# A change to a kernel

A Trainium2 kernel in raw Bass. Each change is traced through the code before it is run; then its result is given, and at the end why.

## The inputs

From the reference program:

~~~python
kernel_name = 'mk_conv_seq_d2_conv_nchw96_r2_7472c2'
~~~

The reference program's inputs, by name, type and shape:

~~~text
x: float32 [8, 48, 96, 96]
L0_conv_w_f: float32 [192, 96, 3, 3]
L0_conv_b_f: float32 [192]
L0_conv_w_b: float32 [192, 96, 3, 3]
L0_conv_b_b: float32 [192]
L0_conv_w_proj: float32 [48, 96]
L0_conv_gamma: float32 [48]
L0_conv_beta: float32 [48]
L1_conv_w_pw1: float32 [288, 48]
L1_conv_bn1_g: float32 [288]
L1_conv_bn1_b: float32 [288]
L1_conv_bn1_m: float32 [288]
L1_conv_bn1_v: float32 [288]
L1_conv_w_dw: float32 [288, 1, 3, 3]
L1_conv_bnd_g: float32 [288]
L1_conv_bnd_b: float32 [288]
L1_conv_bnd_m: float32 [288]
L1_conv_bnd_v: float32 [288]
L1_conv_w_pw2: float32 [48, 288]
L1_conv_bn2_g: float32 [48]
L1_conv_bn2_b: float32 [48]
L1_conv_bn2_m: float32 [48]
L1_conv_bn2_v: float32 [48]
L1_conv_w_mask: float32 [1, 48]
L1_conv_b_mask: float32 [1]
L1_conv_w_sal: float32 [288, 48]
L1_conv_b_sal: float32 [288]
~~~

## The kernel

This version passes the check below. Parts that the changes do not touch are left out, as marked.

~~~python
from contextlib import ExitStack
import numpy as np
import concourse.bass as bass
from concourse import mybir
# ... lines 5 to 10 stand in the diff
B, C, H, W = 8, 48, 96, 96
HB = B // 2
HC = 48
HID = 288
P = 128
LO, HI = 0, 64
PX = H * W
NH = HB * W
WP = W + 2
HG = 96
NG = HID // HG
TOPK = 144
EPS = 1e-5
S1, T1, TAP, SD, TD, W2, NPAR = 0, 1, 2, 11, 12, 13, 64
UNITS = 3
UC = 64
CH = 8
CPX = CH * W
NCH = H // CH
X1_PART = 16 * W
CONSTS = 3 * P + HG + 2 * UNITS * UC
ROW_B = B
P_IMAGES = (0, 4, 1, 5)
D_UNITS = (ROW_B, 2, 6, 3, 7)
D_IMAGES = D_UNITS[1:]
GROUPS = (0, 2, 1, 3)
W_A = 0
W_B = W_A + HB * P
W_DG = W_B + HB * 32
W_P2 = W_DG + len(P_IMAGES) * 9 * 64
W_D2 = W_P2 + len(P_IMAGES) * P
W_B2 = W_D2 + len(D_IMAGES) * 64
# ... lines 43 to 50 stand in the diff
def recurrence(nc, x_steps, w_gates, w_kinds, h_rows):
    STEPS = H
    SETS = 8
    FULL = B * WP
    XC = 16
    XR = C - XC
    KEEP = 40.0
    with ExitStack() as ctx:
        def sb(name, shape, dt=F32):
            return ctx.enter_context(nc.sbuf_tensor(name, shape, dt))
        def sem(name):
            return ctx.enter_context(nc.semaphore(name))
# ... lines 63 to 79 left out
        w_loaded = [sem(f"w_loaded{n}") for n in range(2)]
        w_clear, w_high_ready, w_part_ready, w_low_ready = (
            sem(n) for n in ("w_clear", "w_high_ready", "w_part_ready", "w_low_ready"))
        minus_loaded, kinds_loaded = sem("minus_loaded"), sem("kinds_loaded")
        raw_in = [sem(f"raw_in{e}") for e in range(2)]
        taps_in = [sem(f"taps_in{e}") for e in range(2)]
        last_in = [sem(f"last_in{e}") for e in range(2)]
        first_in = sem("first_in")
        next_in = [sem(f"next_in{e}") for e in range(2)]
        h_stored = [sem(f"h_stored{e}") for e in range(2)]
        dve_clear, pool_clear, cell_clear = sem("dve_clear"), sem("pool_clear"), sem("cell_clear")
# ... lines 91 to 100 left out
        block = ctx.enter_context(nc.Block())
# ... lines 102 to 357 left out
def projection(nc, h_rows, w_proj, y, stats):
    ROWS, BUFS = 2, 4
    TURN = ROWS * BUFS
    with ExitStack() as ctx:
        def sem(name):
            return ctx.enter_context(nc.semaphore(name))
        wp = ctx.enter_context(nc.sbuf_tensor("wp", [2 * HC, 64], F32))
        h_in = [ctx.enter_context(nc.sbuf_tensor(f"h_in{n}", [2 * HC, ROWS, B, W], F32)) for n in range(BUFS)]
        ps = ctx.enter_context(nc.psum_tensor("proj", [P, TURN, 512], F32))
# ... lines 367 to 369 left out
        block = ctx.enter_context(nc.Block())
        @block.sync
        def _(sp):
            for d in range(2):
                sp.dma_start(wp[HC * d:HC * d + HC], w_proj[HI * d:HI * d + HC]).then_inc(wp_loaded, 16)
            def body(i):
                for n in range(BUFS):
                    r = TURN * i + ROWS * n
                    at_least(sp, row_summed, r - TURN + ROWS)
                    sp.dma_start(h_in[n][:], h_rows[BUFS * i + n]).then_inc(h_loaded[n], 16)
            body(0)
            with sp.Fori(1, H // TURN) as i:
                body(i)
        @block.tensor
        def _(pe):
            pe.wait_ge(wp_loaded, 32)
            def body(i, first):
                for k in range(TURN):
                    if k % ROWS == 0:
                        pe.wait_ge(h_loaded[k // ROWS], 16 * i + 16)
                    at_least(pe, row_kept, TURN * (i - 1) + k + 1)
                    for half in range(2):
                        mm = nc.tensor.matmul(ps[64 * half:64 * half + 64, k, 0:NH], wp[:],
                                              h_in[k // ROWS][:, k % ROWS, HB * half:HB * half + HB, :],
                                              start=True, stop=True)
                    mm.then_inc(row_summed, 1)
            body(0, True)
            with pe.Fori(1, H // TURN) as i:
                body(i, False)
        @block.scalar
        def _(act):
            with act.Fori(0, H // TURN) as i:
                for k in range(TURN):
                    act.wait_ge(row_summed, TURN * i + k + 1)
                    nc.scalar.activation(y[:, :, bass.ds(TURN * i + k, 1), :],
                                         ps[:, k, 0:NH].rearrange("p (b r w) -> p b r w", b=HB, r=1),
                                         ACT.Identity).then_inc(row_kept, 1)
        @block.vector
        def _(dve):
            with dve.Fori(0, H // TURN) as i:
                for k in range(TURN):
                    dve.wait_ge(row_kept, TURN * i + k + 1)
# ... lines 412 to 422 stand in the diff
        def sem(name):
            return ctx.enter_context(nc.semaphore(name))
        pairing = sb("pairing", [P, P])
        nv = sb("nv", [P, 4, 8])
        half_stat = sb("half_stat", [P, 2])
        moments = sb("moments", [P, 2])
# ... lines 429 to 449 stand in the diff
                else:
# ... lines 451 to 461 stand in the diff
                act.wait_ge(x_gaps, i + 1)
                load(act, 1, i)
            act.wait_ge(step, 6)
            nc.scalar.activation(root[:], tmp[:], ACT.Sqrt).then_inc(rooted, 1)
            act.wait_ge(step, 13)
            for i in range(PARTS):
                if i + AHEAD < PARTS:
                    if i + AHEAD < BUFS:
                        act.wait_ge(x_gaps, i + AHEAD + 1)
# ... lines 471 to 477 stand in the diff
        def _(dve):
            for n in range(BUFS):
                nc.vector.memset(x_in[n][:], 0.0).then_inc(x_gaps, 1)
            count = [0]
            def then(ins):
                count[0] += 1
                ins.then_inc(step, 1)
                dve.wait_ge(step, count[0])
# ... lines 486 to 494 left out
            nc.vector.tensor_scalar(ratio[:, 0:1], half_stat[:, 0:1], half_stat[:, 0:1], -1.0, ALU.mult,
                                    ALU.mult).then_inc(x_gaps, 1)
# ... lines 497 to 501 left out
            then(nc.vector.tensor_tensor(ratio[:], ratio[:], tmp[:], ALU.mult))
            then(nc.vector.tensor_tensor(ratio[:], ratio[:], root[:], ALU.add))
            then(nc.vector.tensor_scalar(root[:], ratio[:], 0.5, None, ALU.mult))
            then(nc.vector.reciprocal(ratio[:], root[:]))
            then(nc.vector.tensor_tensor(folded[:, 0, :], ratio[:], nv[:, 1, :], ALU.mult))
# ... lines 507 to 521 stand in the diff
            return ctx.enter_context(nc.sbuf_tensor(name, shape, dt))
        def sem(name):
            return ctx.enter_context(nc.semaphore(name))
        ident, ones = cst[:, P:2 * P], cst[:, 2 * P:3 * P]
        before = cst[:, 3 * P:3 * P + HG]
        sal = sb("sal", [HG, NG, B])
        spread = [sb(f"spread{n}", [HG, NG, HG]) for n in range(2)]
        above = sb("above", [HG, NG, B])
# ... lines 530 to 539 stand in the diff
        marks = {}
        @block.sync
        def _(sp):
            for pair in range(HB):
                sp.dma_start(out_lanes[:, pair * PX:(pair + 1) * PX],
                             y[0:HI + C, pair].rearrange("p r w -> p (r w)")).then_inc(copied, 16)
        @block.vector
        def _(dve):
            def do(ins, wait=True):
                d[0] += 1
                ins.then_inc(dve_did, 1)
# ... lines 551 to 556 stand in the diff
            dve.wait_ge(act_did, NG)
            def spread_out(b):
                for g in range(NG):
                    do(nc.vector.tensor_scalar(spread[b % 2][:, g, :], ident[0:HG, 0:HG], sal[:, g, b:b + 1], None,
# ... lines 561 to 575 left out
            marks["chosen"] = d[0]
            dve.wait_ge(pe_did, marks_pe("places", 0))
# ... lines 578 to 583 stand in the diff
            act.wait_ge(pe_did, 1)
            for g in range(NG):
                nc.scalar.activation(sal[:, g, :], ps_s[0:HG, g, :], ACT.Sigmoid, bias=bs[:, g:g + 1],
                                     scale=1.0 / PX).then_inc(act_did, 1)
        @block.tensor
        def _(pe):
            def did(mm, name):
                mm.then_inc(pe_did, 1)
# ... lines 592 to 594 left out
            for g in range(NG):
                for half in range(2):
                    mm = nc.tensor.matmul(ps_s[0:HG, g, HB * half:HB * half + HB], ws[:, half, g, :], sums[:],
# ... lines 598 to 603 stand in the diff
                    pe.wait_ge(dve_did, marks["counted", b - 2])
                did(nc.tensor.matmul(ps_b[b % 2][0:HG, 0:HID], ones[0:HG, 0:HG], spread[b % 2][:], start=True, stop=True),
# ... lines 606 to 613 left out
            for g in range(NG):
                mm = nc.tensor.matmul(ps_t[0:HG, :], ones[0:HG, 0:HG], chosen[:, g, :], start=(g == 0), stop=(g == NG - 1))
# ... lines 616 to 623 left out
def gather(nc, q, cst, par, w1, place, folded, wt, packs, packs_stored, passes):
    with ExitStack() as ctx:
        def sb(name, shape, dt=F32):
            return ctx.enter_context(nc.sbuf_tensor(f"{name}{q}", shape, dt))
        def sem(name):
            return ctx.enter_context(nc.semaphore(f"{name}_{q}"))
        ident = cst[:, P:2 * P]
        at = 3 * P + HG + q * UNITS * UC
# ... lines 632 to 638 left out
        ps_q = [ctx.enter_context(nc.psum_tensor(f"ps_q{q}{n}", [P, 512], F32)) for n in range(2)]
        ps_b = ctx.enter_context(nc.psum_tensor(f"ps_tail{q}", [P, 512], F32))
        cleared, ranked, onehot_ready, gathered, w1_copied, copied, diagonal, last_copied = (
            sem(n) for n in ("cleared", "ranked", "onehot_ready", "gathered", "w1_copied", "copied", "diagonal", "last_copied"))
        block = ctx.enter_context(nc.Block())
# ... lines 644 to 652 left out
        def _(sp):
            def program():
                if q == 1:
                    sp.wait_ge(cleared, 1)
                    sp.wait_ge(w1_copied, B)
                    sp.wait_ge(diagonal, len(P_IMAGES))
                    sp.wait_ge(last_copied, 1)
                    sp.dma_start(packs, wt[:]).then_inc(packs_stored, 16)
            guarded(sp, program)
        @block.gpsimd
        def _(pool):
            def program():
                nc.gpsimd.memset(wt[:, W_B:W_B + HB * 32], 0.0)
                nc.gpsimd.memset(wt[:, W_P2:W_PRM], 0.0).then_inc(cleared, 1)
            guarded(pool, program)
# ... lines 668 to 704 left out
        def _(act):
            def program():
                act.wait_ge(cleared, 1)
                for b in range(B):
                    n, half, pair = b % 2, b // HB, b % HB
                    own = slice(64 * half, 64 * half + 64)
                    act.wait_ge(gathered, b + 1)
                    nc.scalar.activation(wt[own, W_A + P * pair:W_A + P * (pair + 1)], ps_w[n][own, 0:P], ACT.Copy)
                    to = W_B + 32 * pair + 16 * half
                    nc.scalar.activation(wt[own, to:to + 16], ps_w[n][own, P:TOPK], ACT.Copy).then_inc(w1_copied, 1)
            guarded(act, program)
        @block.vector
        def _(dve):
            def program():
# ... lines 719 to 735 left out
                for b in range(B):
# ... lines 737 to 740 left out
                    nc.vector.tensor_copy(wt[:, W_PRM + 13 * b:W_PRM + 13 * b + 13], got[:, 0:W2]).then_inc(ranked, 1)
                    if b in P_IMAGES:
# ... lines 743 to 746 left out
                        nc.vector.tensor_copy(
                            wt[:, W_P2 + P * u:W_P2 + P * (u + 1)].rearrange("p (i c) -> p i c", i=2)[:, :, 0:C],
                            folds[:, :, W2:W2 + C]).then_inc(copied, 1)
# ... lines 750 to 756 left out
                    else:
                        u = D_IMAGES.index(b)
                        nc.vector.tensor_copy(wt[:, W_D2 + 64 * u:W_D2 + 64 * u + C], got[:, W2:W2 + C]).then_inc(copied, 1)
                dve.wait_ge(gathered, B + 1)
                nc.vector.tensor_copy(wt[:, W_PRM + 13 * B:W_PRM + 13 * B + 13], ps_b[:, 0:W2])
                for turn in range(2):
                    for half in range(2):
                        to = W_B2 + P * turn + 64 * half
                        nc.vector.tensor_scalar(wt[:, to:to + C], ps_b[:, NPAR * turn + W2:NPAR * turn + W2 + C],
                                                half_of[:, half:half + 1], None, ALU.mult)
                for x in range(2):
                    for h in range(2):
                        own = slice(64 * h, 64 * h + 64)
# ... lines 770 to 782 stand in the diff
        def sb(name, shape, dt=F32):
# ... lines 784 to 790 stand in the diff
        h2p = [sb(f"h2p{n}", [P, 2, NH]) for n in range(2)]
# ... lines 792 to 809 stand in the diff
            return ap.rearrange("p (m r w) -> p m r w", m=2, w=W)
        def window(h1, tap):
            dy, dx = divmod(tap, 3)
            return h1[:, dy:dy + CH, dx:dx + W].rearrange("p (m r) w -> p m r w", m=2)
        def span(c, r):
            first, last = CH * c - 1 + 5 * r, CH * c + 4 + 5 * r
            lo, hi = max(first, 0), min(last, H)
# ... lines 817 to 821 left out
        def group(c, g):
            return NZ * c + g
        ALL_JOBS = job(NCH - 1, 4)
        ALL_D, ALL_P, ALL_Z = ND * NCH, NP * NCH, NZ * NCH
# ... lines 826 to 829 left out
        def over_passes(eng, one_pass):
            n = eng.value_load(passes[0:1, 0:1], min_val=1, max_val=2)
            one_pass(0)
            with eng.If(n > 1):
                one_pass(1)
# ... lines 835 to 871 stand in the diff
                def slot_job(c, slot, r):
                    which = [v for v in images(c, slot) if v[1] < NCH]
                    pw1(job(c, slot, r), r, *which)
                def taps(c, k, ready, these):
                    u = NP * c + k
                    h1 = h1p[k % 2]
                    if these[0] == 0:
                        pe.wait_ge(relu1_done, J + ready + 3)
                        pe.wait_ge(relu2p_done, PU + u + 1)
                    for tap in these:
                        dy, dx = divmod(tap, 3)
                        to = W_DG + 64 * (9 * k + tap)
                        for m in range(2):
                            for i in range(2):
                                own = slice(64 * i, 64 * i + 64)
                                mm = nc.tensor.matmul(psd[64 * m:64 * m + 64, i, 0:NH], wt[own, to:to + 64],
                                                      h1[own, dy + 4 * m:dy + 4 * m + 4, dx:dx + W],
# ... lines 889 to 904 stand in the diff
                            for half in range(2):
                                u = 2 * pair + half
                                for m in range(2):
                                    own = slice(64 * m, 64 * m + 64)
# ... lines 909 to 911 left out
                    else:
                        pe.wait_ge(relu2_done, D + ND * c + D_UNITS.index(pair + HB) + 2)
                        for m in range(2):
                            for half in range(2):
                                d = D_UNITS.index(pair + HB * half)
                                to = W_D2 + 64 * D_IMAGES.index(pair + HB * half)
                                nc.tensor.matmul(ps2[64 * half:64 * half + 64, m, 0:NH], wt[:, to:to + 64],
                                                 acc[(ND * c + d) % 4][:, m * NH:(m + 1) * NH], start=True, stop=False,
                                                 skip_group_check=True)
                    if pair < 2:
                        pe.wait_ge(relu2_done, D + ND * c + 2)
                    for m in range(2):
                        lane = 32 * ((pair + 2 * m) % HB)
                        mm = nc.tensor.matmul(ps2[:, m, 0:NH], wt[lane:lane + 32, W_B2 + P * m:W_B2 + P * (m + 1)],
                                              h2b[lane:lane + 32, m, :], start=False, stop=True, skip_group_check=True)
                    mm.then_inc(pw2_done, 1)
# ... lines 928 to 930 left out
                pw1_b(2, 0)
                for c in range(NCH):
# ... lines 933 to 967 stand in the diff
            over_passes(pe, one_pass)
        @block.scalar
        def _(act):
            act.sem_inc(relu1_done, 1)
# ... lines 972 to 978 stand in the diff
                def clear_edge(h1, c, r):
                    if c == 0 and r == 0:
                        nc.scalar.activation(h1[:, 0, 1:1 + W], zeros[:], ACT.Copy)
                    if c == NCH - 1 and r == 1:
# ... lines 983 to 991 left out
                def keep(b, c, r, bank, part):
                    h1 = h1_of(b, c)
                    lo, hi, first = span(c, r)
                    clear_edge(h1, c, r)
                    return nc.scalar.activation(h1[:, first:first + hi - lo, 1:1 + W],
                                                ps1[:, bank, 0:(hi - lo) * W].rearrange("p (r w) -> p r w", w=W), ACT.Relu,
                                                bias=par(b, T1), scale=par(b, S1))
                def relu1(j, r, *which):
                    act.wait_ge(pw1_done, J + j + 2)
# ... lines 1001 to 1013 stand in the diff
                def product(c, s, j):
                    d = ND * c + s
                    act.wait_ge(relu1_done, J + j + 2)
                    if s == 4:
                        act.wait_ge(relu2_done, D + ND * c + 2)
                    elif c:
                        act.wait_ge(pw2_done, Z + group(c - 1, 1 if s < 2 else 3) + 2)
                    nc.scalar.activation(rows(acc[d % 4][:]), window(h1d[d % 2], 0), ACT.Copy,
                                         scale=par(D_UNITS[s], TAP)).then_inc(prod_done, 1)
                def relu2(c, s):
# ... lines 1024 to 1026 left out
                    if s:
                        b = D_UNITS[s]
                        nc.scalar.activation(a[:], a[:], ACT.Relu, bias=par(b, TD), scale=par(b, SD)).then_inc(relu2_done, 1)
                        return
                    if c:
                        act.wait_ge(pw2_done, Z + group(c - 1, 3) + 2)
                    nc.scalar.activation(h2b[:, 0, :], a[:, 0:NH], ACT.Relu, bias=par(ROW_B, TD), scale=par(ROW_B, SD))
                    for x in range(2):
                        own, to = slice(64 * x, 64 * x + 64), slice(64 * (1 - x), 64 * (1 - x) + 64)
                        col = W_PRB + 2 * x
                        last = nc.scalar.activation(h2b[to, 1, :], a[own, NH:2 * NH], ACT.Relu, bias=wt[own, col + 1:col + 2],
                                                    scale=wt[own, col:col + 1])
                    last.then_inc(relu2_done, 1)
                def relu2p(c, k):
                    u = NP * c + k
                    act.wait_ge(taps_done, PU + u + 2)
                    if k >= 2:
                        act.wait_ge(pw2_done, Z + group(c, 0) + 2)
                    elif c:
                        act.wait_ge(pw2_done, Z + group(c - 1, 2) + 2)
                    for i in range(2):
                        col = W_PRF + 4 * k + 2 * i
# ... lines 1049 to 1060 stand in the diff
                relu1_b(2, 0)
                product(0, 0, 2)
                for c in range(NCH):
# ... lines 1064 to 1077 stand in the diff
                    slot_job(c, 2, 0)
                    relu2(c, 1)
                    slot_job(c, 2, 1)
                    product(c, 3, job(c, 2, 1))
# ... lines 1082 to 1108 stand in the diff
                def add_taps(c, s, these):
                    d = ND * c + s
                    if these[0] == 1:
                        dve.wait_ge(prod_done, D + d + 2)
                    for tap in these:
                        if tap > 1:
                            dve.wait_ge(chain, (TAPS - 1) * (D + d) + tap - 1)
                        a = rows(acc[d % 4][:])
                        nc.vector.scalar_tensor_tensor(a, window(h1d[d % 2], tap), par(D_UNITS[s], TAP + tap), a, ALU.mult,
# ... lines 1118 to 1127 stand in the diff
                for c in range(NCH):
# ... lines 1129 to 1157 stand in the diff
                Z = ALL_Z * o
                for n in range(ALL_Z):
                    c, g = divmod(n, NZ)
                    at = GROUPS[g] * PX + c * CPX
                    pool.wait_ge(zm_done, Z + n + 2)
                    pool.dma_start(out_lanes[:, at:at + CPX], z[n % 2][0:HI + C],
                                   accum_op=ALU.add).then_inc(out_added[n % 2], 16)
                for added in out_added:
                    pool.wait_ge(added, 16 * (ALL_Z // 2) * (o + 1))
            over_passes(pool, one_pass)
# ... lines 1168 to 1173 stand in the diff
            return ctx.enter_context(nc.sbuf_tensor(name, shape, dt))
        sums = sb("sums", [P, HB])
        folded = sb("folded", [P, 2, 8])
# ... lines 1177 to 1182 stand in the diff
            stats = own.enter_context(nc.sbuf_tensor("stats", [P, 6 * H], F32))
            projection(nc, h_rows, w_proj, y, stats)
            cst = own.enter_context(nc.sbuf_tensor("cst", [P, CONSTS], F32))
            par = own.enter_context(nc.sbuf_tensor("par", [HG, NG, NPAR], F32))
            w1 = own.enter_context(nc.sbuf_tensor("w1", [HG, NG, 64], F32))
            place = own.enter_context(nc.sbuf_tensor("place", [HG, NG, B], F32))
            ws = own.enter_context(nc.sbuf_tensor("ws", [P, 2, NG, HG], F32))
            bs = own.enter_context(nc.sbuf_tensor("bs", [HG, NG], F32))
            loaded = own.enter_context(nc.semaphore("selection_loaded"))
# ... lines 1192 to 1202 stand in the diff
           L1_conv_bn2_g, L1_conv_bn2_b, L1_conv_bn2_m, L1_conv_bn2_v, L1_conv_w_mask, L1_conv_b_mask,
           L1_conv_w_sal, L1_conv_b_sal):
# ... lines 1205 to 1241 left out
    norms = np.zeros((P, 4, 8), np.float32)
# ... lines 1243 to 1252 left out
    consts = np.zeros((P, 3 * P + HG + units * UC), np.float32)
    for half in range(2):
# ... lines 1255 to 1272 left out
    w_mask = np.zeros((P, P), np.float32)
    w_mask[LO:LO + C, LO:LO + C] = arr(L1_conv_w_mask).reshape(C, 1)
    w_mask[HI:HI + C, HI:HI + C] = arr(L1_conv_w_mask).reshape(C, 1)
    b_mask = np.zeros((P, 1), np.float32)
# ... lines 1277 to 1294 left out
~~~

## The check

Each version is built for the chip and then run in the instruction-level simulator with its race detector on. The run must end, and the outputs must be finite and agree with the reference within bounds. A version can fail by a data race, a semaphore race, a deadlock, NaN or inf, wrong values, a read of memory that it has not written, or a refusal by the build. The simulator fills memory that was never written with NaN and refuses most reads of bytes that still belong to an earlier tile.

## Change 1, to the kernel above

~~~diff
--- before.py
+++ after.py
@@ -5,6 +5,7 @@
 F32 = mybir.dt.float32
 F32R = mybir.dt.float32r
 I32 = mybir.dt.int32
+BF16 = mybir.dt.bfloat16
 ACT = mybir.ActivationFunctionType
 ALU = mybir.AluOpType
 AX = mybir.AxisListType
@@ -43,8 +44,8 @@
 W_PRM = W_B2 + 2 * P
 W_PRF = W_PRM + 13 * (B + 1)
 W_PRB = W_PRF + 4 * len(P_IMAGES)
-W_ZS = W_PRB + 4
-WCOLS = W_ZS + 2
+W_ZT = W_PRB + 4
+WCOLS = W_ZT + 1
 def at_least(eng, sem, value):
     if not isinstance(value, int) or value > 0:
         eng.wait_ge(sem, value)
@@ -412,11 +413,13 @@
                     nc.vector.bn_stats(stats[:, bass.ds((TURN * i + k) * 6, 6)],
                                        y[:, :, bass.ds(TURN * i + k, 1), :]).then_inc(row_measured, 1)
             dve.wait_ge(row_measured, H)
-def residual(nc, y, stats, consts, norms, x_lanes, sums, folded, prefetch):
+def residual(nc, y, stats, consts, norms, x_lanes, sums, folded, prefetch, w_mask, b_mask, mask_rows, masks_stored):
     PART = X1_PART
     PARTS = HB * PX // PART
     BUFS = 6
     AHEAD = 3
+    BLOCK = 512
+    BLOCKS = PX // BLOCK
     with ExitStack() as ctx:
         def sb(name, shape, dt=F32):
             return ctx.enter_context(nc.sbuf_tensor(name, shape, dt))
@@ -429,21 +432,35 @@
         root = sb("root", [P, 8])
         ratio = sb("ratio", [P, 8])
         tmp = sb("tmp", [P, 8])
+        w_one = sb("w_one", [P, 63])
+        limit = sb("limit", [P, 2])
         x_in = [sb(f"x_in{n}", [P, PART]) for n in range(BUFS)]
+        masks = stats[:, 0:BLOCK].bitcast(BF16).rearrange("p (h x) -> p h x", h=2)
         part_sums = sb("part_sums", [P, PARTS])
         ps = ctx.enter_context(nc.psum_tensor("moment_ps", [P, 2], F32))
+        logits = ctx.enter_context(nc.psum_tensor("logits", [P, 2, BLOCK], F32))
+        one_clear, mask_loaded, limit_ready, logits_done, masks_ready = (
+            sem(n) for n in ("one_clear", "mask_loaded", "limit_ready", "logits_done", "masks_ready"))
         pairing_loaded, nv_loaded, x_gaps = sem("pairing_loaded"), sem("nv_loaded"), sem("x_gaps")
         x_loaded = [[sem(f"x2_loaded{half}{n}") for n in range(BUFS)] for half in range(2)]
         step, averaged, rooted, relued, added = (sem(n) for n in ("step", "averaged", "rooted", "relued", "added"))
         block = ctx.enter_context(nc.Block())
         def load(eng, half, i):
             n = i % BUFS
-            eng.dma_start(x_in[n][64 * half:64 * half + C],
-                          x_lanes[half, :, i * PART:(i + 1) * PART]).then_inc(x_loaded[half][n], 16)
+            at = i % HB * PX + i // HB * PART
+            eng.dma_start(x_in[n][64 * half:64 * half + C], x_lanes[half, :, at:at + PART]).then_inc(x_loaded[half][n], 16)
+        def own(i):
+            return y[:, i % HB].rearrange("p r w -> p (r w)")[:, i // HB * PART:(i // HB + 1) * PART]
         @block.sync
         def _(sp):
             sp.dma_start(pairing[:], consts[:, 0:P]).then_inc(pairing_loaded, 16)
             sp.dma_start(nv[:], norms).then_inc(nv_loaded, 16)
+            sp.wait_ge(one_clear, 1)
+            for half in range(2):
+                lanes = slice(64 * half, 64 * half + 64)
+                sp.dma_start(w_one[lanes, 31:32], w_mask[lanes, 64 * half:64 * half + 1],
+                             allow_slow_non_contiguous=True).then_inc(mask_loaded, 16)
+            sp.dma_start(limit[:, 0:1], b_mask).then_inc(mask_loaded, 16)
             for i in range(PARTS):
                 if i < BUFS:
                     sp.wait_ge(x_gaps, i + 1)
@@ -451,11 +468,26 @@
                     sp.wait_ge(added, i - BUFS + 1)
                 load(sp, 0, i)
             prefetch(sp)
+            sp.wait_ge(masks_ready, 1)
+            for pair in range(HB):
+                sp.dma_start(mask_rows[:, pair].rearrange("h (j x) -> j h x", x=BLOCK),
+                             masks[32 * pair:32 * pair + BLOCKS]).then_inc(masks_stored, 16)
         @block.tensor
         def _(pe):
             pe.wait_ge(pairing_loaded, 16)
             pe.wait_ge(step, 3)
             nc.tensor.matmul(ps[:], pairing[:], moments[:], start=True, stop=True).then_inc(averaged, 1)
+            pe.wait_ge(mask_loaded, 48)
+            for j in range(BLOCKS):
+                if j % 3 == 0:
+                    pe.wait_ge(added, HB * (j // 3 + 1))
+                for pair in range(HB):
+                    for half in range(2):
+                        lanes = slice(64 * half, 64 * half + 64)
+                        mm = nc.tensor.matmul(logits[32 * pair:32 * pair + 32, half, :], w_one[lanes, 31 - j:63 - j],
+                                              y[lanes, pair].rearrange("p r w -> p (r w)")[:, BLOCK * j:BLOCK * (j + 1)],
+                                              start=(j == 0), stop=(j == BLOCKS - 1), skip_group_check=True)
+            mm.then_inc(logits_done, 1)
         @block.scalar
         def _(act):
             for i in range(AHEAD):
@@ -471,7 +503,7 @@
                     else:
                         act.wait_ge(added, i + AHEAD - BUFS + 1)
                     load(act, 1, i + AHEAD)
-                at = y[:].rearrange("p b r w -> p (b r w)")[:, i * PART:(i + 1) * PART]
+                at = own(i)
                 nc.scalar.activation(at, at, ACT.Relu, bias=folded[:, 1, 7:8],
                                      scale=folded[:, 0, 7:8]).then_inc(relued, 1)
         @block.vector
@@ -507,15 +539,23 @@
             nc.vector.tensor_tensor(tmp[:], folded[:, 0, :], nv[:, 3, :], ALU.mult).then_inc(x_gaps, 1)
             dve.wait_ge(x_gaps, BUFS + 3)
             then(nc.vector.tensor_tensor(folded[:, 1, :], nv[:, 2, :], tmp[:], ALU.subtract))
+            dve.wait_ge(mask_loaded, 48)
+            nc.vector.tensor_scalar(limit[:, 1:2], limit[:, 0:1], -1.0, None, ALU.mult).then_inc(limit_ready, 1)
             for i in range(PARTS):
                 dve.wait_ge(relued, i + 1)
                 for half in range(2):
                     dve.wait_ge(x_loaded[half][i % BUFS], 16 * (i // BUFS) + 16)
-                at = y[:].rearrange("p b r w -> p (b r w)")[:, i * PART:(i + 1) * PART]
+                at = own(i)
                 nc.vector.scalar_tensor_tensor(at, at, 1.0, x_in[i % BUFS][:], ALU.mult, ALU.add,
                                                accum_out=part_sums[:, i:i + 1]).then_inc(added, 1)
             dve.wait_ge(added, PARTS)
-            then(nc.vector.tensor_reduce(sums[:], part_sums[:].rearrange("p (b n) -> p b n", b=HB), AX.X, ALU.add))
+            then(nc.vector.tensor_reduce(sums[:], part_sums[:].rearrange("p (n b) -> p b n", b=HB), AX.X, ALU.add))
+            dve.wait_ge(limit_ready, 1)
+            dve.wait_ge(logits_done, 1)
+            nc.vector.tensor_scalar(masks, logits[:], limit[:, 1:2], None, ALU.is_ge).then_inc(masks_ready, 1)
+        @block.gpsimd
+        def _(pool):
+            nc.gpsimd.memset(w_one[:], 0.0).then_inc(one_clear, 1)
 def selection(nc, sums, folded, cst, ws, bs, par, loaded, place, passes, y, out_lanes, copied):
     with ExitStack() as ctx:
         def sb(name, shape, dt=F32):
@@ -530,10 +570,13 @@
         chosen = sb("chosen", [HG, NG, B])
         scratch = sb("scratch", [HG, NG, HID])
         most = sb("most", [HG, 1])
+        scales = sb("scales", [C, C])
         ps_s = ctx.enter_context(nc.psum_tensor("ps_s", [P, NG, B], F32))
         ps_b = [ctx.enter_context(nc.psum_tensor(f"ps_b{n}", [P, 512], F32)) for n in range(2)]
         ps_p = ctx.enter_context(nc.psum_tensor("ps_p", [P, NG, B], F32))
+        ps_z = ctx.enter_context(nc.psum_tensor("ps_z", [P, C], F32))
         ps_t = ctx.enter_context(nc.psum_tensor("ps_t", [P, B], F32))
+        scales_ready, scales_spread, w2_scaled = (sem(n) for n in ("scales_ready", "scales_spread", "w2_scaled"))
         dve_did, pe_did, act_did = (sem(n) for n in ("dve_did", "pe_did", "act_did"))
         block = ctx.enter_context(nc.Block())
         d, t = [0], [0]
@@ -551,6 +594,7 @@
                 if wait:
                     dve.wait_ge(dve_did, d[0])
             dve.wait_ge(loaded, 80)
+            nc.vector.tensor_scalar(scales[:], ident[0:C, 0:C], folded[0:C, 0, 6:7], None, ALU.mult).then_inc(scales_ready, 1)
             for g in range(NG):
                 do(nc.vector.tensor_copy(par[:, g, S1:T1 + 1], folded[0:HG, :, g]), False)
                 do(nc.vector.tensor_copy(par[:, g, SD:TD + 1], folded[0:HG, :, NG + g]), False)
@@ -578,6 +622,10 @@
             do(nc.vector.scalar_tensor_tensor(place[:], ps_p[0:HG], 1.0, chosen[:], ALU.add, ALU.mult))
             do(nc.vector.tensor_scalar(place[:], place[:], -1.0, None, ALU.add))
             do(nc.vector.tensor_reduce(most[:], ps_t[0:HG], AX.X, ALU.max))
+            dve.wait_ge(scales_spread, 1)
+            for g in range(NG):
+                nc.vector.tensor_tensor(par[:, g, W2:W2 + C], par[:, g, W2:W2 + C], ps_z[0:HG], ALU.mult).then_inc(w2_scaled, 1)
+            dve.wait_ge(w2_scaled, NG)
             do(nc.vector.tensor_scalar(passes[0:1, 0:1], most[0:1], float(TOPK), 1.0, ALU.is_gt, ALU.add))
         @block.scalar
         def _(act):
@@ -598,6 +646,8 @@
                                           start=(g == 0 and half == 0), stop=(g == NG - 1 and half == 1),
                                           skip_group_check=True)
             did(mm, ("sal", 0))
+            pe.wait_ge(scales_ready, 1)
+            nc.tensor.matmul(ps_z[0:HG, :], ones[0:C, 0:HG], scales[:], start=True, stop=True).then_inc(scales_spread, 1)
             for b in range(B):
                 pe.wait_ge(dve_did, marks["spread", b])
                 if b >= 2:
@@ -770,13 +820,12 @@
                         turn = x ^ h
                         nc.vector.tensor_copy(wt[own, W_PRB + 2 * x:W_PRB + 2 * x + 2],
                                               ps_b[own, NPAR * turn + SD:NPAR * turn + TD + 1])
-                nc.vector.tensor_copy(wt[:, W_ZS:W_ZS + 1], folded[:, 0, 6:7])
                 if q == 0:
-                    nc.vector.tensor_copy(wt[:, W_ZS + 1:W_ZS + 2], folded[:, 1, 6:7]).then_inc(last_copied, 1)
+                    nc.vector.tensor_copy(wt[:, W_ZT:W_ZT + 1], folded[:, 1, 6:7]).then_inc(last_copied, 1)
                 else:
-                    nc.vector.memset(wt[:, W_ZS + 1:W_ZS + 2], 0.0).then_inc(last_copied, 1)
+                    nc.vector.memset(wt[:, W_ZT:W_ZT + 1], 0.0).then_inc(last_copied, 1)
             guarded(dve, program)
-def bottleneck(nc, w_mask, b_mask, y, out_lanes, wt, packs, passes, copied):
+def bottleneck(nc, y, out_lanes, wt, packs, passes, copied, mask_rows, masks_stored):
     NP, ND, NZ = len(P_IMAGES), len(D_UNITS), len(GROUPS)
     JOBS = 9
     with ExitStack() as ctx:
@@ -784,7 +833,7 @@
             return ctx.enter_context(nc.sbuf_tensor(name, shape, dt))
         def sem(name):
             return ctx.enter_context(nc.semaphore(name))
-        wm, threshold = sb("wm", [P, P]), sb("threshold", [P, 2])
+        mask = [sb(f"mask{n}", [P, CPX], BF16) for n in range(2)]
         h1p = [sb(f"h1p{n}", [P, CH + 2, WP]) for n in range(2)]
         h1d = [sb(f"h1d{n}", [P, CH + 2, WP]) for n in range(2)]
         acc = [sb(f"acc{n}", [P, CPX]) for n in range(4)]
@@ -792,18 +841,17 @@
         h2b = sb("h2b", [P, 2, NH])
         z = [sb(f"z{n}", [P, CPX]) for n in range(2)]
         zeros = sb("zeros", [P, W])
-        ps1 = ctx.enter_context(nc.psum_tensor("ps1", [P, 2, 512], F32))
+        ps1 = ctx.enter_context(nc.psum_tensor("ps1", [P, 4, 512], F32))
         psd = ctx.enter_context(nc.psum_tensor("psd", [P, 2, 512], F32))
         ps2 = ctx.enter_context(nc.psum_tensor("ps2", [P, 2, 512], F32))
-        psm = ctx.enter_context(nc.psum_tensor("psm", [P, 2, 512], F32))
-        mask_loaded, threshold_ready, borders = (
-            sem(n) for n in ("mask_loaded", "threshold_ready", "borders"))
+        borders = sem("borders")
+        mask_in = [sem(f"mask_in{n}") for n in range(2)]
         w_in = sem("w_in")
         out_added = [sem(f"out_added{n}") for n in range(2)]
         pw1_done, relu1_done, prod_done, chain, acc_done, relu2_done = (
             sem(n) for n in ("pw1_done", "relu1_done", "prod_done", "chain", "acc_done", "relu2_done"))
         taps_done, relu2p_done = sem("taps_done"), sem("relu2p_done")
-        pw2_done, mask_done, z_done, zm_done = (sem(n) for n in ("pw2_done", "mask_done", "z_done", "zm_done"))
+        pw2_done, zm_done = sem("pw2_done"), sem("zm_done")
         def par(unit, col):
             return wt[:, W_PRM + 13 * unit + col:W_PRM + 13 * unit + col + 1]
         def rows(ap):
@@ -835,37 +883,46 @@
         block = ctx.enter_context(nc.Block())
         @block.sync
         def _(sp):
-            sp.dma_start(wm[:], w_mask).then_inc(mask_loaded, 16)
-            sp.dma_start(threshold[:, 0:1], b_mask).then_inc(mask_loaded, 16)
             sp.sem_inc(w_in, 16)
+            sp.wait_ge(borders, 7)
+            def masks(o):
+                for n in range(ALL_Z):
+                    c, g = divmod(n, NZ)
+                    sp.wait_ge(zm_done, ALL_Z * o + max(n - 1, 0) + 1)
+                    for half in range(2):
+                        a = mask_rows[half, GROUPS[g], c * CPX:(c + 1) * CPX]
+                        every = bass.AP(tensor=a.tensor, offset=a.offset, ap=[[0, C], [1, CPX]])
+                        sp.dma_start(mask[n % 2][64 * half:64 * half + C], every).then_inc(mask_in[n % 2], 16)
+            masks(0)
             npass = sp.value_load(passes[0:1, 0:1], min_val=1, max_val=2)
             with sp.If(npass > 1):
                 for added in out_added:
                     sp.wait_ge(added, 16 * (ALL_Z // 2))
                 sp.dma_start(wt[:], packs).then_inc(w_in, 16)
+                masks(1)
                 sp.wait_ge(w_in, 32)
         @block.tensor
         def _(pe):
-            pe.wait_ge(mask_loaded, 32)
             def one_pass(o):
                 J, D, PU, Z = ALL_JOBS * o, ALL_D * o, ALL_P * o, ALL_Z * o
                 def begin(j):
-                    pe.wait_ge(relu1_done, J + j + 1)
+                    at_least(pe, relu1_done, J + j)
+                    return j % 2 * 2
                 def pw1(j, r, *which):
-                    begin(j)
+                    bank = begin(j)
                     for b, c in which:
                         half, pair = b // HB, b % HB
                         own = slice(64 * half, 64 * half + 64)
                         lo, hi, _ = span(c, r)
-                        mm = nc.tensor.matmul(ps1[:, half, 0:(hi - lo) * W], wt[own, W_A + P * pair:W_A + P * (pair + 1)],
+                        mm = nc.tensor.matmul(ps1[:, bank + half, 0:(hi - lo) * W], wt[own, W_A + P * pair:W_A + P * (pair + 1)],
                                               y[own, pair, lo:hi, :], start=True, stop=True)
                     mm.then_inc(pw1_done, 1)
                 def pw1_b(j, c):
-                    begin(j)
+                    bank = begin(j)
                     for r in range(2):
                         lo, hi, _ = span(c, r)
                         for pair in range(HB):
-                            mm = nc.tensor.matmul(ps1[32 * pair:32 * pair + 32, r, 0:(hi - lo) * W],
+                            mm = nc.tensor.matmul(ps1[32 * pair:32 * pair + 32, bank + r, 0:(hi - lo) * W],
                                                   wt[:, W_B + 32 * pair:W_B + 32 * (pair + 1)],
                                                   y[:, pair, lo:hi, :], start=True, stop=True)
                     mm.then_inc(pw1_done, 1)
@@ -889,16 +946,9 @@
                                                       start=(tap == 0), stop=(tap == 8), skip_group_check=True)
                     if these[-1] == 8:
                         mm.then_inc(taps_done, 1)
-                def mask(c, g):
+                def pw2(c, g):
                     n, pair = group(c, g), GROUPS[g]
                     pe.wait_ge(zm_done, Z + n + 1)
-                    for m in range(2):
-                        mm = nc.tensor.matmul(psm[:, m, 0:NH], wm[:], y[:, pair, CH * c + 4 * m:CH * c + 4 * m + 4, :],
-                                              start=True, stop=True)
-                    mm.then_inc(mask_done, 1)
-                def pw2(c, g):
-                    n, pair = group(c, g), GROUPS[g]
-                    pe.wait_ge(z_done, Z + n + 1)
                     if pair < 2:
                         pe.wait_ge(relu2p_done, PU + NP * c + 2 * pair + 3)
                         for i in range(2):
@@ -933,35 +983,27 @@
                     slot_job(c, 0, 0)
                     taps(c, 0, 0 if c == 0 else job(c - 1, 3), (0, 1, 2))
                     slot_job(c, 0, 1)
-                    if c:
-                        mask(c - 1, 2)
                     taps(c, 0, None, (3, 4, 5, 6, 7, 8))
                     if c:
                         pw2(c - 1, 3)
                     slot_job(c, 1, 0)
                     taps(c, 1, job(c, 0), (0, 1, 2))
                     slot_job(c, 1, 1)
-                    if c:
-                        mask(c - 1, 3)
                     taps(c, 1, None, (3, 4, 5, 6, 7, 8))
                     slot_job(c, 2, 0)
                     taps(c, 2, job(c, 1), (0, 1, 2))
                     slot_job(c, 2, 1)
                     pw2(c, 0)
                     taps(c, 2, None, (3, 4, 5, 6, 7, 8))
-                    mask(c, 0)
                     slot_job(c, 3, 0)
                     taps(c, 3, job(c, 2), (0, 1, 2))
                     slot_job(c, 3, 1)
+                    pw2(c, 1)
                     taps(c, 3, None, (3, 4, 5, 6, 7, 8))
                     if c + 1 < NCH:
                         pw1_b(job(c, 4), c + 1)
-                    mask(c, 1)
-                    pw2(c, 1)
                     pw2(c, 2)
-                mask(NCH - 1, 2)
                 pw2(NCH - 1, 3)
-                mask(NCH - 1, 3)
             pe.sem_inc(pw1_done, 1)
             pe.sem_inc(taps_done, 1)
             pe.sem_inc(pw2_done, 1)
@@ -972,7 +1014,6 @@
             act.sem_inc(relu2p_done, 1)
             act.sem_inc(relu2_done, 1)
             act.sem_inc(prod_done, 1)
-            act.sem_inc(z_done, 1)
             act.wait_ge(borders, 5)
             def one_pass(o):
                 J, D, PU, Z = ALL_JOBS * o, ALL_D * o, ALL_P * o, ALL_Z * o
@@ -1001,13 +1042,13 @@
                     for b, c in which:
                         if r == 0:
                             free(b, c)
-                        done = keep(b, c, r, b // HB, r)
+                        done = keep(b, c, r, j % 2 * 2 + b // HB, r)
                     done.then_inc(relu1_done, 1)
                 def relu1_b(j, c):
                     act.wait_ge(pw1_done, J + j + 2)
                     free(ROW_B, c)
                     for r in range(2):
-                        done = keep(ROW_B, c, r, r, r)
+                        done = keep(ROW_B, c, r, j % 2 * 2 + r, r)
                     done.then_inc(relu1_done, 1)
                 def slot_job(c, slot, r):
                     relu1(job(c, slot, r), r, *[v for v in images(c, slot) if v[1] < NCH])
@@ -1049,12 +1090,6 @@
                         last = nc.scalar.activation(h2p[k % 2][:, i, :], psd[:, i, 0:NH], ACT.Relu, bias=wt[:, col + 1:col + 2],
                                                     scale=wt[:, col:col + 1])
                     last.then_inc(relu2p_done, 1)
-                def norm2(c, g):
-                    n = group(c, g)
-                    act.wait_ge(pw2_done, Z + n + 2)
-                    at_least(act, out_added[n % 2], 16 * (Z // 2 + n // 2))
-                    nc.scalar.activation(z[n % 2][:].rearrange("p (m n) -> p m n", m=2), ps2[:, :, 0:NH], ACT.Identity,
-                                         bias=wt[:, W_ZS + 1:W_ZS + 2], scale=wt[:, W_ZS:W_ZS + 1]).then_inc(z_done, 1)
                 act.wait_ge(w_in, 16 * o + 16)
                 relu1(0, 0, (0, 0))
                 relu1(1, 1, (0, 0))
@@ -1064,14 +1099,11 @@
                     slot_job(c, 0, 0)
                     if c:
                         relu2(c - 1, 4)
-                        norm2(c - 1, 2)
                     slot_job(c, 0, 1)
                     product(c, 1, job(c, 0, 1))
                     relu2p(c, 0)
                     slot_job(c, 1, 0)
                     relu2(c, 0)
-                    if c:
-                        norm2(c - 1, 3)
                     slot_job(c, 1, 1)
                     product(c, 2, job(c, 1, 1))
                     relu2p(c, 1)
@@ -1082,27 +1114,20 @@
                     relu2p(c, 2)
                     slot_job(c, 3, 0)
                     relu2(c, 2)
-                    norm2(c, 0)
                     slot_job(c, 3, 1)
                     product(c, 4, job(c, 3, 1))
                     relu2p(c, 3)
                     if c + 1 < NCH:
                         relu1_b(job(c, 4), c + 1)
                     relu2(c, 3)
-                    norm2(c, 1)
                     if c + 1 < NCH:
                         product(c + 1, 0, job(c, 4))
                 relu2(NCH - 1, 4)
-                norm2(NCH - 1, 2)
-                norm2(NCH - 1, 3)
             over_passes(act, one_pass)
         @block.vector
         def _(dve):
             dve.sem_inc(acc_done, 1)
             dve.sem_inc(zm_done, 1)
-            dve.wait_ge(mask_loaded, 32)
-            nc.vector.tensor_scalar(threshold[:, 1:2], threshold[:, 0:1], -1.0, None, ALU.mult).then_inc(threshold_ready, 1)
-            dve.wait_ge(threshold_ready, 1)
             def one_pass(o):
                 D, Z = ALL_D * o, ALL_Z * o
                 TAPS = 8
@@ -1118,10 +1143,11 @@
                                                        ALU.add).then_inc(acc_done if tap == TAPS else chain, 1)
                 def masked(c, g):
                     n = group(c, g)
-                    dve.wait_ge(mask_done, Z + n + 1)
-                    dve.wait_ge(z_done, Z + n + 2)
-                    zv = z[n % 2][:].rearrange("p (m n) -> p m n", m=2)
-                    nc.vector.scalar_tensor_tensor(zv, psm[:, :, 0:NH], threshold[:, 1:2], zv, ALU.is_ge,
+                    dve.wait_ge(pw2_done, Z + n + 2)
+                    dve.wait_ge(mask_in[n % 2], 32 * (Z // 2 + n // 2 + 1))
+                    at_least(dve, out_added[n % 2], 16 * (Z // 2 + n // 2))
+                    zm, m = (v[n % 2][:].rearrange("p (m n) -> p m n", m=2) for v in (z, mask))
+                    nc.vector.scalar_tensor_tensor(zm, ps2[:, :, 0:NH], wt[:, W_ZT:W_ZT + 1], m, ALU.add,
                                                    ALU.mult).then_inc(zm_done, 1)
                 FIRST, SECOND = (1, 2, 3, 4), (5, 6, 7, 8)
                 dve.wait_ge(w_in, 16 * o + 16)
@@ -1129,29 +1155,29 @@
                     add_taps(c, 0, FIRST)
                     if c:
                         masked(c - 1, 2)
-                    add_taps(c, 0, SECOND[:1])
-                    add_taps(c, 0, SECOND[1:])
+                    add_taps(c, 0, SECOND)
                     add_taps(c, 1, FIRST)
                     if c:
                         masked(c - 1, 3)
-                    add_taps(c, 1, SECOND[:1])
-                    add_taps(c, 1, SECOND[1:])
+                    add_taps(c, 1, SECOND)
                     add_taps(c, 2, FIRST + SECOND)
                     add_taps(c, 3, FIRST)
                     masked(c, 0)
-                    add_taps(c, 3, SECOND[:1])
-                    add_taps(c, 3, SECOND[1:])
-                    add_taps(c, 4, FIRST + SECOND[:3])
+                    add_taps(c, 3, SECOND)
+                    add_taps(c, 4, FIRST)
                     masked(c, 1)
-                    add_taps(c, 4, SECOND[3:])
+                    add_taps(c, 4, SECOND)
                 for g in (2, 3):
                     masked(NCH - 1, g)
             over_passes(dve, one_pass)
         @block.gpsimd
         def _(pool):
+            pool.wait_ge(masks_stored, 16 * HB)
             nc.gpsimd.memset(zeros[:], 0.0).then_inc(borders, 1)
             for n, buf in enumerate(h1p + h1d):
                 pool.wait_ge(borders, n + 1)
+                nc.gpsimd.memset(buf[:], 0.0).then_inc(borders, 1)
+            for n, buf in enumerate(mask):
                 nc.gpsimd.memset(buf[:], 0.0).then_inc(borders, 1)
             pool.wait_ge(copied, 16 * HB)
             def one_pass(o):
@@ -1168,6 +1194,7 @@
 def build(nc, x_steps, x_lanes, w_gates, w_kinds, w_proj, norms, consts, w_sal, b_sal, hid, w_pw1, w_mask, b_mask, out):
     h_rows = nc.dram_tensor("h_rows", [H // 2, 2 * HC, 2, B, W], F32).ap()
     packs = nc.dram_tensor("packs", [P, WCOLS], F32).ap()
+    mask_rows = nc.dram_tensor("mask_rows", [2, HB, PX], BF16).ap()
     recurrence(nc, x_steps, w_gates, w_kinds, h_rows)
     with ExitStack() as ctx:
         def sb(name, shape, dt=F32):
@@ -1177,6 +1204,7 @@
         passes = sb("passes", [1, 1], I32)
         packs_stored = ctx.enter_context(nc.semaphore("packs_stored"))
         copied = ctx.enter_context(nc.semaphore("x1_copied"))
+        masks_stored = ctx.enter_context(nc.semaphore("masks_stored"))
         y = sb("y", [P, HB, H, W])
         wt = sb("wt", [P, WCOLS])
         with ExitStack() as own:
@@ -1192,11 +1220,12 @@
             def prefetch(sp):
                 for to, src in ((cst, consts), (ws, w_sal), (bs, b_sal), (par, hid), (w1, w_pw1)):
                     sp.dma_start(to[:], src).then_inc(loaded, 16)
-            residual(nc, y, stats, consts, norms, x_lanes, sums, folded, prefetch)
+            residual(nc, y, stats, consts, norms, x_lanes, sums, folded, prefetch, w_mask, b_mask, mask_rows,
+                     masks_stored)
             selection(nc, sums, folded, cst, ws, bs, par, loaded, place, passes, y, out, copied)
             for q in (1, 0):
                 gather(nc, q, cst, par, w1, place, folded, wt, packs, packs_stored, passes)
-        bottleneck(nc, w_mask, b_mask, y, out, wt, packs, passes, copied)
+        bottleneck(nc, y, out, wt, packs, passes, copied, mask_rows, masks_stored)
 def kernel(x, L0_conv_w_f, L0_conv_b_f, L0_conv_w_b, L0_conv_b_b, L0_conv_w_proj, L0_conv_gamma, L0_conv_beta,
            L1_conv_w_pw1, L1_conv_bn1_g, L1_conv_bn1_b, L1_conv_bn1_m, L1_conv_bn1_v, L1_conv_w_dw,
            L1_conv_bnd_g, L1_conv_bnd_b, L1_conv_bnd_m, L1_conv_bnd_v, L1_conv_w_pw2,
~~~

### Trace

1. Hunks in order.
   - BF16 is added. W_ZS (2 columns) becomes W_ZT (1 column).
   - `residual`: new `w_one`, `limit`, PSUM `logits` and `masks` (a view of `stats`); parts are visited pair-fastest; new semaphores, mask DMAs, 18 logit blocks on PE, a threshold on DVE, a memset on Pool.
   - `selection`: `scales`, `ps_z`, and W2 columns of `par` scaled.
   - `gather`: the scale column is dropped.
   - `bottleneck`: `wm`, `psm`, `norm2`, `mask` and `z_done` go; `ps1` grows to 4 banks; mask tiles arrive by SP; `masked` reads `ps2`; the PE, ACT and DVE orders move.
   - `build`: `mask_rows`, `masks_stored`, new arguments.

2. Part order. PART=1536, PARTS=24. i=0 is pair 0 at 0; i=13 is pair 1 at 4608; i=23 is pair 3 at 7680, ending at 9216. `load` and `own` share this map. Column i is n*4+b, and the reduce now reads `"p (n b) -> p b n"`. The sums stay per pair.

3. Do the logits read finished `y`? `pe.wait_ge(added, HB * (j // 3 + 1))`, made where `j % 3 == 0`: j=0 waits 4, j=6 waits 12 (for block 8 too), j=15 waits 24 (for block 17 too). Block j lies in 1536-column part j//3 of each pair, so the waits cover it. `w_one[lanes, 31 - j:63 - j]` places the weight at output row j; j=17 gives 14:46 of 63 columns. Rows 18-31 become zeros.

4. Do accumulation groups clear each other? The Trainium skill's PSUM page says a first matmul clears one bank by the written quadrants. Each pair has its quadrant and each half its bank, so the eight groups are separate, and the two row tiles never share a bank. This assumes that `logits` starts on a bank although `moment_ps` of 8 bytes precedes it; the Trainium skill does not say how the raw allocator places it, and no printed line shows a conflict.

5. `w_one`: Pool clears, `one_clear` gates the DMAs, and 48 on `mask_loaded` gates PE and DVE. The columns 0 and 64 of `w_mask` hold the weight for their halves, zero on pad rows. `limit[:, 1:2]` is guarded by `limit_ready`.

6. Does the new threshold row match? `limit` is now used on partition 32*pair+j, including 48, 49, 112 and 113. The printed line is `b_mask = np.zeros((P, 1), np.float32)`; its filling is left out. If only channel rows are filled and the bias is nonzero, the last two blocks of pairs 1 and 3 would use zero: pair 1 at 48-49, pair 3 at 112-113. That remains unsettled and is no finding from printed lines.

7. `masks` covers 512 of 576 fp32 columns, viewed as 1024 bf16, shape [P,2,512]. Its DVE write follows the statistics use on the same engine with waits between. Its four DMAs may outlive the block, but `stats` stays allocated through `gather`. In `bottleneck`, Pool waits `masks_stored` 64 before any memset, ACT waits `borders` 5, and DVE follows ACT and SP. No reused byte is written early, and `mask_rows` is complete before SP reads it.

8. Selection. `scales` is diag(folded scale) on 48 rows; ones.T @ scales gives each column's scale on 96 rows. The columns 13:61 of `par` fit NPAR=64. `scales_ready`, `scales_spread` and `w2_scaled` order the chain, and gather starts in a later block. Scaling W2 and then adding the shift equals the removed `norm2`; pass 1 keeps shift 0 and the scaled weights.

9. `borders` counts zeros 1, four h1 buffers 2-5, masks 6-7. Could ACT's wait for 5 be met by a mask memset? Pool reaches the fifth memset with `borders` at 4; the mask memsets follow in the same queue. The PSUM page calls the GpSimdE queue strict FIFO. The skill's GPSIMD warning concerns one core reading another core's writes, which these memsets do not do. SP waits all 7 before its mask DMAs.

10. Mask tiles. SP at n=0,1 waits `zm_done` 1 (the initial increment), n=2 waits 2, which is group 0 masked, n=47 waits 47. Each tile adds 32 to `mask_in[n % 2]`; DVE waits 32, 32, 64, and for n=47 768. Pass 1 begins at 24*32. No second pair on a semaphore is issued before the first is consumed. Pad rows keep Pool's zeros. The source repeats one DRAM row, which the DMA page allows.

11. `ps1` buffers. Job j done leaves `relu1_done` at J+j+2, so `at_least(pe, relu1_done, J + j)` proves job j-2 drained. j=0 skips, j=1 needs the initial 1, j=2 needs job 0. ACT uses the same `j % 2 * 2`. The calls number 3+12*8+11=110, even, so pass 1 keeps parity. PSUM totals 4+2+2=8 banks.

12. `ps2` and `z`. `pw2` group n waits `zm_done` Z+n+1, so n-1 was read. `masked` waits `pw2_done` Z+n+2 and `out_added` for n-2 before overwriting `z`. The bf16 mask and fp32 PSUM input are one SBUF and one PSUM tensor, and the output goes to SBUF, so the PSUM write rule does not arise.

13. Is there a cycle? Middle c=5: `pw2(5,1)` needs `relu2(5,2)` and `masked(5,0)`. The latter follows FIRST of unit 3, needing `product(5,3)`, which ACT issues before `relu2p(5,2)`. ACT then waits for taps(5,2), already queued ahead on PE. `relu2p(5,3)` needs taps(5,3), which follow `pw2(5,1)`. `pw2(5,2)` needs `masked(5,1)` after `product(5,4)`, issued ahead of `relu2p(5,3)`. `pw2(5,3)` comes in c=6 after ACT's `relu2(5,4)`. At the end, groups 2 and 3 are masked in order. For c=0 the optional groups are absent on all engines. The waits of `h2p`, `h2b` and `acc` name `pw2_done` (`relu2_done` for `acc` at `s == 4`) and remain.

14. Space. `y` 147456, `wt` 4106*4=16424, three small 84. Bottleneck adds 3072+15680+12288+6144+3072+6144+384=46784: 210748 bytes. Residual adds 9708 shared and 37972 own: 211644. The Trainium skill gives about 208 KiB, 212992, so both fit.

15. The riskiest access is the split `ps1` reuse, closed by J+j; next is the reuse of `stats` memory under DMA, closed by `pool.wait_ge(masks_stored, 16 * HB)`. The residual doubts are the unseen fill of `b_mask` and the placement of `logits`. The forecast is a pass.

Verdict before the run: it passes the check (chance of passing: 68 in 100).

### Result

The version passed the check.

## Why change 1 passed

A near version failed with a data race:

~~~text
RaceCondition: Single-core race (core 0)
WRITE(spread0) without proper synchronization with prior op READ(x_in0) that updates masks_stored to 16, but this WRITE only waited on masks_stored >= 0. The prior op is SDMA packets on HWDGE queue of SP (qSPDynamicHW) engines 0,1,2,3,4,5,6,7,8 (#1060 on engine 0).
Prior Instruction I-2014 :  SP DMACopy wait:S[masks_ready]>=1 out=[dt.bfloat16@mask_rows_set:[[512, 18], [36864, 2], [1, 512]]] in=[dt.bfloat16@x_in0_set:[[3072, 18], [512, 2], [1, 512]]] queue=qSPDynamicHW mode=Copy oob_is_err=True cce_op=AluOpType.bypass single_packet=False ant_dge_precooked=True  update:S[masks_stored]+=16
[cut]
~~~

From that version to this one:

~~~diff
--- before.py
+++ after.py
@@ -436,5 +436,5 @@
         limit = sb("limit", [P, 2])
         x_in = [sb(f"x_in{n}", [P, PART]) for n in range(BUFS)]
-        masks = x_in[0][:, 0:BLOCK].bitcast(BF16).rearrange("p (h x) -> p h x", h=2)
+        masks = stats[:, 0:BLOCK].bitcast(BF16).rearrange("p (h x) -> p h x", h=2)
         part_sums = sb("part_sums", [P, PARTS])
         ps = ctx.enter_context(nc.psum_tensor("moment_ps", [P, 2], F32))
@@ -540,4 +540,6 @@
             dve.wait_ge(x_gaps, BUFS + 3)
             then(nc.vector.tensor_tensor(folded[:, 1, :], nv[:, 2, :], tmp[:], ALU.subtract))
+            dve.wait_ge(mask_loaded, 48)
+            nc.vector.tensor_scalar(limit[:, 1:2], limit[:, 0:1], -1.0, None, ALU.mult).then_inc(limit_ready, 1)
             for i in range(PARTS):
                 dve.wait_ge(relued, i + 1)
@@ -548,6 +550,4 @@
                                                accum_out=part_sums[:, i:i + 1]).then_inc(added, 1)
             dve.wait_ge(added, PARTS)
-            dve.wait_ge(mask_loaded, 48)
-            nc.vector.tensor_scalar(limit[:, 1:2], limit[:, 0:1], -1.0, None, ALU.mult).then_inc(limit_ready, 1)
             then(nc.vector.tensor_reduce(sums[:], part_sums[:].rearrange("p (n b) -> p b n", b=HB), AX.X, ALU.add))
             dve.wait_ge(limit_ready, 1)
@@ -886,5 +886,4 @@
             sp.sem_inc(w_in, 16)
             sp.wait_ge(borders, 7)
-            sp.wait_ge(masks_stored, 16 * HB)
             def masks(o):
                 for n in range(ALL_Z):
@@ -1174,4 +1173,5 @@
         @block.gpsimd
         def _(pool):
+            pool.wait_ge(masks_stored, 16 * HB)
             nc.gpsimd.memset(zeros[:], 0.0).then_inc(borders, 1)
             for n, buf in enumerate(h1p + h1d):
~~~

The easiest place to break is the four SP mask DMAs. They are issued at the end of `residual`, and nothing in that block waits for them. They read `masks`, now the first 512 fp32 columns of `stats`. `stats` is entered on `own` in `build`, so it outlives `residual`, `selection` and both `gather` calls. No later tile can take its bytes until `bottleneck`.

There `pool.wait_ge(masks_stored, 16 * HB)` requires 64, all four DMAs, before Pool's first memset. ACT waits for `borders` 5. SP waits for 7 before it loads masks. DVE's first add waits for `prod_done` from ACT. So the reuse of those bytes, and the DRAM reads of `mask_rows`, come after the stores.

The near version put `masks` in `x_in[0]`, local to `residual`. The message names the pair: a WRITE of `spread0`, in `selection`, against the DMA's READ of `x_in0`, with `masks_stored >= 0` waited. Its only printed wait, `sp.wait_ge(masks_stored, 16 * HB)`, stood on SP in `bottleneck`, after `selection`. The rule, from the message, is that a new tenant's write must be ordered after the DMA's read of the old bytes. Moving the `limit` instructions does not affect this pair.

On a chip. No chip run of this version is shown, and a pass in the simulator leaves that open.

The trace in hindsight. The forecast was right. Step 7 decided it: `stats` lives through `gather`, and Pool waits for 64. Step 15 names that line, though it ranks `ps1` reuse first.

Step 13 is false in one phrase, "taps(5,3), which follow `pw2(5,1)`": taps 0 to 2 are issued before `pw2(c, 1)`, and only 3 to 8 follow it. `taps_done` still comes from tap 8, and what taps 0 to 2 wait for, `relu1_done` of `job(c, 2, 1)` and `relu2p(c, 2)`, does not need `pw2(c, 1)`, so no cycle results.

The byte totals 210748 and 211644, the 110 jobs and the 768 recount correctly. Step 11 rests partly on the left-out `job`, step 6 on the left-out fill of `b_mask`, step 4 on the allocator. The pass shows the outputs agreed and no conflict arose for these inputs. It does not show how `b_mask` is filled.

To carry over. When a DMA left in flight at the end of a block reads a scoped buffer, find the first later tile that may take those bytes and check that its write is ordered after the DMA's read, for instance by a wait for its full semaphore count; a wait in a still later block is too late.
